# A change to a kernel

A Trainium2 kernel in raw Bass. Each change is traced through the code before it is run; then its result is given, and at the end why.

## The inputs

From the reference program:

~~~python
kernel_name = 'mk_conv_preact_d2_conv_nchw384_34d6cf'
~~~

The reference program's inputs, by name, type and shape:

~~~text
x: float32 [8, 384, 64, 64]
L0_conv_Wq: float32 [384, 384]
L0_conv_bq: float32 [384]
L0_conv_Wk: float32 [384, 384]
L0_conv_bk: float32 [384]
L0_conv_Wv: float32 [384, 384]
L0_conv_bv: float32 [384]
L0_conv_Wfc: float32 [384, 384]
L0_conv_bfc: float32 [384]
L1_conv_fft_filter: float32 [384, 8, 5]
L1_conv_w_in: float32 [384, 384]
L1_conv_w_dw: float32 [384, 1, 3, 3]
L1_conv_w_out: float32 [384, 192]
~~~

## The kernel

This version passes the check below. Parts that the changes do not touch are left out, as marked.

~~~python
import math
import numpy as np
import concourse.bass as bass
from concourse import mybir
from contextlib import ExitStack
B, C, H, W = 8, 384, 64, 64
NTOK = H * W
P = 128
KB = C // P
CHUNK = 512
NCH = NTOK // CHUNK
ROWS = CHUNK // W
TPC = CHUNK // P
NT = NCH * TPC
HEADS, HD = 6, 64
HALF = C // 2
ROT = HALF // 2
GROUP = C // 32
PATCH = 8
HP, WP = H + 2, W + 2
TAPS = 9
GN_EPS = 1e-5
NORM_EPS = 1e-6
THETA = 10000.0
GBLOCKS = [(k, m) for m in range(KB) for k in range(KB) if abs(k - m) <= 1]
# ... lines 26 to 33 left out
    def source_sin(ang):
        s = np.sin(ang)
        return np.concatenate([s[..., nf:], -s[..., :nf]], axis=-1)
# ... lines 37 to 87 left out
def build_program(nc, x, wqkv_t, bqk, bv, wfc_t, bfc, filt, w_in_t, w_dw, w_out_t,
                  cos_h, sin_h, cs_w, mats, gavg, rowpick, out, images=B):
    fp32, fp32r = mybir.dt.float32, mybir.dt.float32r
    ALU, ACT, AX = mybir.AluOpType, mybir.ActivationFunctionType, mybir.AxisListType
    ds = bass.ds
    x_v = x.rearrange("b (k p) (c n) -> b p k c n", p=P, n=CHUNK)
    out_v = out.rearrange("b (k p) (c n) -> b p k c n", p=P, n=CHUNK)
    x1_dram = nc.dram_tensor("x1_scratch", (images, C, NTOK), fp32, kind="Internal").ap()
    x1_v = x1_dram.rearrange("b (k p) (c n) -> b p k c n", p=P, n=CHUNK)
    ctx = ExitStack()
    with ctx:
        def sb(name, shape, dt=fp32):
            return ctx.enter_context(nc.sbuf_tensor(name, shape, dt))
        def sem(name):
            return ctx.enter_context(nc.semaphore(name))
# ... lines 103 to 118 left out
        win_lo = sb("win_lo", [P, KB, C], fp32r)
        wdw = sb("wdw", [P, KB, TAPS])
        wout = sb("wout", [P, 2, C])
        fsel = sb("fsel", [P, C])
        bn_x = sb("bn_x", [P, KB, NCH, 6])
        bn_x1 = sb("bn_x1", [P, KB, NCH, 6])
        mv = sb("mv", [P, 2, KB, 2])
        dev = sb("dev", [P, 2, KB])
        gmean = sb("gmean", [P, 2, KB])
        gvar = sb("gvar", [P, 2, KB])
        gstd = sb("gstd", [P, 2, KB])
        rstd = sb("rstd", [P, 2, KB])
        newt = sb("newt", [P, 2, KB])
        counted = sb("counted", [P, 32])
        ksum = sb("ksum", [P, KB])
        nrm = sb("nrm", [P, TPC * HEADS])
        big = sb("big", [P, KB * HP * WP])
        q_all = big[:, 0:NT * C].rearrange("p (t c) -> p t c", c=C)
        filt_img = big[:, :].rearrange("p (k y z) -> p k y z", k=KB, z=WP)
        xa = sb("xa", [P, 2, KB, CHUNK])
        xr = sb("xr", [P, 2, KB, CHUNK])
        def overlay(*variants):
            made = []
            for variant in variants[:-1]:
                with ExitStack() as inner:
                    made.append([inner.enter_context(nc.sbuf_tensor(n, s, d)) for n, s, d in variant])
            made.append([sb(n, s, d) for n, s, d in variants[-1]])
            return made
        (kvfix, kdiag, kv_t, kbc, mout, qt), (x_hi, x_lo) = overlay(
            [("kvfix", [P, KB, P], fp32), ("kdiag", [P, KB, P], fp32), ("kv_t", [P, KB, P], fp32),
             ("kbc", [P, C], fp32), ("mout", [P, KB, C], fp32), ("qt", [P, 2, KB, CHUNK], fp32)],
            [("x_hi", [P, 2, KB, CHUNK], fp32r), ("x_lo", [P, 2, KB, CHUNK], fp32r)])
        (w_raw, ), (qn, ), (t1, t2, kt), (tb, gb, acc, gel) = overlay(
            [("w_raw", [P, KB, 3 * C], fp32)],
            [("qn", [P, 2, TPC, C], fp32)],
# ... lines 154 to 157 left out
        bank = [ctx.enter_context(nc.psum_tensor(f"bank{j}", [P, 512], fp32)) for j in range(8)]
        KVB = 6
# ... lines 160 to 166 left out
        s_xa = [sem(f"s_xa{j}") for j in range(2)]
        s_xr = [sem(f"s_xr{j}") for j in range(2)]
        s_st = [sem(f"s_st{j}") for j in range(2)]
        s_stat = sem("s_stat")
        s_x1s = sem("s_x1s")
        s_nrm = sem("s_nrm")
# ... lines 173 to 189 left out
        s_qt = sem("s_qt")
        s_out = sem("s_out")
        s_res = sem("s_res")
        s_gs = sem("s_gs")
        s_gp = sem("s_gp")
        s_ga = sem("s_ga")
        s_tm = sem("s_tm")
        s_t = sem("s_t")
        s_dft = sem("s_dft")
        s_f = sem("s_f")
        s_inv = sem("s_inv")
        s_img = sem("s_img")
        s_brd = sem("s_brd")
        s_dw = sem("s_dw")
        s_gel = sem("s_gel")
        s_gate = sem("s_gate")
        s_past = sem("s_past")
        AHEAD = {s_lo: 2, s_xfree: 2, s_rope: 2, s_v: 2, s_kv: 2, s_tp: 6, s_qt: 2, s_res: 6, s_t: 2,
                 s_dft: 2, s_f: 2, s_inv: 2, s_img: 2, s_x1s: 2, s_out: 6, s_elu: 2, s_qn: 1,
                 s_gate: 2, s_st[0]: 16, s_st[1]: 16}
        def steps(eng, total, lo, hi, body):
            for c in range(lo):
                body(c, c // 2, c, c % 2)
            with eng.Fori(0, (hi - lo) // 2) as k:
                for u in range(2):
                    body(k * 2 + (lo + u), k + (lo + u) // 2, None, (lo + u) % 2)
            for c in range(hi, total):
                body(c, c // 2, c, c % 2)
        def within(edge, a, b, off=0):
            return edge is None or a <= edge + off < b
        def chunk_of(view, i, c):
            return view[ds(i, 1), :, :, ds(c, 1), :].rearrange("b p k c n -> (b p) k (c n)")
        SPLIT = [(0, HALF, HD ** -0.5), (HALF, 2 * HALF, 1.0), (2 * HALF, 3 * HALF, HD ** -0.5),
                 (3 * HALF, 4 * HALF, 1.0), (4 * HALF, 6 * HALF, 1.0)]
        NCST = 12
        def by_patches(ap):
            return ap.rearrange("p (r w s) -> p w r s", r=ROWS, s=16)
        block = ctx.enter_context(nc.Block())
        @block.sync
        def _(sp):
            sp.dma_start(w_raw[:, :, :], wqkv_t.rearrange("(k p) n -> p k n", p=P)).then_inc(s_raw, 16)
            for dst, src in ((t_cosh, cos_h), (t_sinh, sin_h), (t_csw, cs_w), (t_mats, mats), (t_gavg, gavg),
                             (t_rowpick, rowpick), (bfc_c, bfc), (wdw, w_dw), (wout, w_out_t)):
                sp.dma_start(dst[:], src).then_inc(s_cst, 16)
            sp.dma_start(bv_bc[:], bv[0:1, :].to_broadcast([P, C])).then_inc(s_cst, 16)
            sp.dma_start(wfc[:], wfc_t.rearrange("(k p) n -> p k n", p=P)).then_inc(s_cst, 16)
            sp.wait_ge(s_init, 1)
            sp.dma_start(fsel[0:filt.shape[0], :], filt).then_inc(s_cst, 16)
            for c in range(NCH):
                if c >= 2:
                    sp.wait_ge(s_stat, c - 1)
                sp.dma_start(xa[:, c % 2], x_v[0, :, :, c, :]).then_inc(s_xa[c % 2], 16)
            sp.wait_ge(s_setup_v, 1)
            sp.dma_start(w_raw[:, :, 0:C], w_in_t.rearrange("(k p) n -> p k n", p=P)).then_inc(s_raw, 16)
            sp.dma_start(w_raw[:, 0, C:3 * C], bqk[0:1, :].to_broadcast([P, 2 * C])).then_inc(s_raw, 16)
            sp.wait_ge(s_stat, NCH)
            def wait(sem, value):
                sp.wait_ge(sem, value)
                sp.sem_inc(s_past, 1)
            with sp.Fori(0, images) as i:
                def load_a(c, h, edge, par):
                    wait(s_lo, i * 16 + c + 1)
                    sp.dma_start(xa[:, par], chunk_of(x_v, i, c)).then_inc(s_xa[par], 16)
                steps(sp, NCH, 0, NCH, load_a)
                wait(s_lo, i * 16 + (NCH + 2))
                def part_b(c, h, edge, par):
                    if within(edge, 0, NCH):
                        wait(s_stat, i * 8 + c + (NCH - 1))
                        sp.dma_start(xa[:, par], chunk_of(x_v, (i + 1) & (images - 1), c)).then_inc(s_xa[par], 16)
                    if within(edge, 0, NCH, -2):
                        wait(s_res, (i * 16 + c) * 3 + 3)
                        sp.dma_start(chunk_of(x1_v, i, c - 2), xr[:, par]).then_inc(s_st[par], 16)
                    if within(edge, 0, NCH):
                        wait(s_x1s, i * 8 + c + 1)
                        wait(s_st[par], (i * 8 + h + 1) * 16)
                        sp.dma_start(xr[:, par], chunk_of(x_v, i, c)).then_inc(s_xr[par], 16)
                steps(sp, NCH + 2, 2, NCH, part_b)
                wait(s_stat, i * 8 + 2 * NCH)
                wait(s_x1s, i * 8 + (NCH + 2))
                def load_c(c, h, par):
                    wait(s_lo, i * 16 + c + (NCH + 1))
                    wait(s_st[par], (i * 8 + h + 2) * 16)
                    sp.dma_start(xa[:, par], chunk_of(x1_v, i, c)).then_inc(s_xa[par], 16)
                load_c(0, 0, 0)
                load_c(1, 0, 1)
                def part_c(c, h, edge, par):
                    if within(edge, 0, NCH, 2):
                        load_c(c + 2, h + 1, par)
                    if within(edge, 0, NCH, -2):
                        wait(s_res, (i * 16 + c + NCH) * 3 + 3)
                        sp.dma_start(chunk_of(out_v, i, c - 2), xr[:, par]).then_inc(s_st[par], 16)
                    if within(edge, 0, NCH):
                        wait(s_st[par], (i * 8 + h + 5) * 16)
                        sp.dma_start(xr[:, par], chunk_of(x1_v, i, c)).then_inc(s_xr[par], 16)
                steps(sp, NCH + 2, 2, NCH - 2, part_c)
            for par in range(2):
                wait(s_st[par], (images * 8 + 1) * 16)
        @block.gpsimd
        def _(gp):
            nc.gpsimd.memset(fsel[:], 0.0)
            nc.gpsimd.memset(ones_f[:], 1.0)
            nc.gpsimd.memset(vt[:, :, :, P:P + 1], 1.0)
            for j, (s, n) in enumerate(AHEAD.items()):
                nc.gpsimd.memset(counted[:, j:j + 1], 0.0).then_inc(s, n)
            nc.gpsimd.memset(counted[:, len(AHEAD):], 0.0).then_inc(s_init, 1)
            def low_part(m, k, par, patches=False):
                if k == 0:
                    gp.wait_ge(s_hi, m + 1)
                dst, src, hi = x_lo[:, par, k], xa[:, par, k], x_hi[:, par, k].bitcast(fp32)
                if patches:
                    dst, hi = (ap.rearrange("p (w r s) -> p w r s", r=ROWS, s=16) for ap in (dst, hi))
                    src = by_patches(src)
                ins = nc.gpsimd.tensor_tensor(dst, src, hi, ALU.subtract)
                if k == KB - 1:
                    ins.then_inc(s_lo, 1)
            def rotated_sum(T, p2):
                gp.wait_ge(s_rope, T + 3)
                a = t1[:, p2].rearrange("p b s (t f) -> p (b s) t f", t=2)
                b = t2[:, p2].rearrange("p b s (t f) -> p (b s) t f", t=2)
                nc.gpsimd.tensor_tensor(a, a, b[:, :, ::-1, :], ALU.add).then_inc(s_add, 1)
            with gp.Fori(0, images) as i:
                for k in range(KB):
                    low_part(i * 16, k, 0)
                rotated_sum(i * NT, 0)
                def part_a(c, h, edge, par):
                    T = (i * 8 + c) * 4
                    for j in range(TPC):
                        if j < KB and within(edge, 0, NCH, 1):
                            low_part(i * 16 + c + 1, j, 1 - par)
                        if j < TPC - 1 or within(edge, 0, NCH, 1):
                            rotated_sum(T + j + 1, (j + 1) % 2)
                steps(gp, NCH, 0, NCH - 2, part_a)
                gp.wait_ge(s_ka, i * 3 + 1)
                gp.sem_inc(s_past, 1)
                def part_b(c, h, edge, par):
                    n = i * 8 + c
                    gp.wait_ge(s_tp, n * 3 + 3)
                    nc.gpsimd.tensor_tensor(qn[:, par], q_all[:, ds(c * 4, 4), :],
                                            kbc[:, :].unsqueeze(1).to_broadcast([P, TPC, C]), ALU.mult)\
                        .then_inc(s_prod, 1)
                steps(gp, NCH, 0, NCH, part_b)
                gp.wait_ge(s_qn, i * NCH + (NCH + 1))
                gp.sem_inc(s_past, 1)
                nc.gpsimd.memset(filt_img[:, :, 0:HP:HP - 1, :], 0.0)
                nc.gpsimd.memset(filt_img[:, :, 1:HP - 1, 0:WP:WP - 1], 0.0).then_inc(s_brd, 1)
                for k in range(KB):
                    low_part(i * 16 + NCH, k, 0, patches=True)
                def part_c(c, h, edge, par):
                    for k in range(KB):
                        low_part(i * 16 + c + (NCH + 1), k, 1 - par, patches=True)
                steps(gp, NCH - 1, 0, NCH - 2, part_c)
        @block.scalar
        def _(act):
            act.wait_ge(s_init, 1)
            def high_part(m, par, patches=False):
                act.wait_ge(s_nrm, m + 1)
                act.wait_ge(s_xfree, m + 1)
                if patches:
                    for k in range(KB):
                        ins = nc.scalar.activation(x_hi[:, par, k].rearrange("p (w r s) -> p w r s", r=ROWS, s=16),
                                                   by_patches(xa[:, par, k]), ACT.Copy)
                else:
                    ins = nc.scalar.activation(x_hi[:, par], xa[:, par], ACT.Copy)
                ins.then_inc(s_hi, 1)
            def tile_a(T, p2):
                act.wait_ge(s_add, T + 1)
                nc.scalar.activation(t2[:, p2], t1[:, p2], ACT.Exp).then_inc(s_exp, 1)
                act.wait_ge(s_qkv, T * 3 + 3)
                act.wait_ge(s_kv, T + 1)
                nc.scalar.activation(vt[:, p2, :, 0:P], bank[3 * p2 + 2][:, 0:C].rearrange("p (k n) -> p k n", k=KB),
                                     ACT.Copy).then_inc(s_v, 1)
                act.wait_ge(s_exp, T * 2 + 1)
                nc.scalar.activation(t1[:, p2], t1[:, p2], ACT.Relu).then_inc(s_exp, 1)
            def group_root(f):
                act.wait_ge(s_gs, f * 10 + 5)
                nc.scalar.activation(gstd[:, :, :], gvar[:, :, :], ACT.Sqrt).then_inc(s_ga, 1)
            group_root(0)
            with act.Fori(0, images) as i:
                high_part(i * 16, 0)
                tile_a(i * NT, 0)
                def part_a(c, h, edge, par):
                    T = (i * 8 + c) * 4
                    for j in range(TPC):
                        if j == 0 and within(edge, 0, NCH, 1):
                            high_part(i * 16 + c + 1, 1 - par)
                        if j < TPC - 1 or within(edge, 0, NCH, 1):
                            tile_a(T + j + 1, (j + 1) % 2)
                steps(act, NCH, 0, NCH - 2, part_a)
                act.wait_ge(s_kp, i * 5 + 1)
                nc.scalar.activation(kbc[:, :], bank[0][:, 0:C], ACT.Copy).then_inc(s_ka, 1)
                act.wait_ge(s_kp, i * 5 + 2)
                nc.scalar.activation(kv_t[:, :, :], bank[1][:, 0:C].rearrange("p (k n) -> p k n", k=KB), ACT.Copy)\
                    .then_inc(s_ka, 1)
                for j in range(KB):
                    act.wait_ge(s_kp, i * 5 + 3 + j)
                    ins = nc.scalar.activation(mout[:, j], bank[2 + j][:, 0:C], ACT.Copy)
                ins.then_inc(s_ka, 1)
                def part_b(c, h, edge, par):
                    n = i * 8 + c
                    act.wait_ge(s_out, (i * 16 + c) * 3 + 3)
                    for j in range(KB):
                        act.wait_ge(s_tp, n * 3 + (j + 7))
                        nc.scalar.activation(qt[:, par, j], bank[(par + j) % 2][:, :], ACT.Copy).then_inc(s_qt, 1)
                steps(act, NCH, 0, NCH, part_b)
                group_root(i + 1)
                def copy_t(T, p2):
                    act.wait_ge(s_tm, T + 1)
                    act.wait_ge(s_dft, T + 1)
                    nc.scalar.activation(tb[:, p2], bank[p2][:, 0:C], ACT.Copy).then_inc(s_t, 1)
                def copy_img(T, c, j):
                    act.wait_ge(s_inv, T + 3)
                    dst = filt_img[:, :, ds(c * ROWS + 1, ROWS), 1 + 16 * j:17 + 16 * j]
                    src = bank[4][:, 0:C].rearrange("p (k r s) -> p k r s", k=KB, s=16)
                    nc.scalar.activation(dst, src, ACT.Copy).then_inc(s_img, 1)
                def gelus(c):
                    n = i * 8 + c
                    act.wait_ge(s_dw, n * 27 + 25)
                    act.wait_ge(s_out, (i * 16 + c) * 3 + 3 * (NCH + 2))
                    nc.scalar.activation(gel[:, 0], acc[:, 0], ACT.Gelu).then_inc(s_gel, 1)
                    act.wait_ge(s_dw, n * 27 + 27)
                    nc.scalar.activation(gel[HD:P, 1], acc[0:HD, 2], ACT.Gelu).then_inc(s_gel, 1)
                high_part(i * 16 + NCH, 0, patches=True)
                def part_c(c, h, edge, par):
                    T = (i * 8 + c) * 4
                    if within(edge, 0, NCH):
                        copy_t(T, 0)
                        copy_t(T + 1, 1)
                        copy_t(T + 2, 0)
                        copy_img(T, c, 0)
                        copy_t(T + 3, 1)
                        copy_img(T + 1, c, 1)
                        if within(edge, 0, NCH, 1):
                            high_part(i * 16 + c + (NCH + 1), 1 - par, patches=True)
                        copy_img(T + 2, c, 2)
                        copy_img(T + 3, c, 3)
                    if within(edge, 0, NCH, -1):
                        gelus(c - 1)
                steps(act, NCH + 1, 1, NCH - 1, part_c)
        @block.vector
        def _(dve):
            dve.wait_ge(s_init, 1)
            nc.vector.tensor_copy(ones_r[:], ones_f[:])
            nc.vector.memset(bn_x1[:], 1.0)
            nc.vector.memset(gvar[:], 1.0)
            dve.wait_ge(s_raw, 16)
            count = [0]
            def link(ins):
                count[0] += 1
                ins.then_inc(s_setup_p, 1)
                dve.wait_ge(s_setup_p, count[0])
            def split(hi, lo, raw, scale):
                link(nc.vector.tensor_scalar(hi, raw, scale, None, ALU.mult))
                return nc.vector.scalar_tensor_tensor(lo, raw, scale, hi.bitcast(fp32), ALU.mult, ALU.subtract)
            for a, b, scale in SPLIT:
                ins = split(w_hi[:, :, a:b], w_lo[:, :, a:b], w_raw[:, :, a:b], scale)
            ins.then_inc(s_setup_v, 1)
            def x_stats(h, par, c):
                dve.wait_ge(s_xa[par], h * 16)
                for k in range(KB):
                    ins = nc.vector.bn_stats(bn_x[:, k, ds(c, 1), :].rearrange("p c s -> p (c s)"), xa[:, par, k])
                ins.then_inc(s_stat, 1)
            for c in range(NCH):
                x_stats(c // 2 + 1, c % 2, c)
            dve.wait_ge(s_raw, 48)
            link(split(win_hi[:], win_lo[:], w_raw[:, :, 0:C], 1.0))
            dve.wait_ge(s_cst, NCST * 16)
            for a, b, scale in SPLIT[:4]:
                hi, raw = qkbias[:, a:b], w_raw[:, 0, C + a:C + b]
                tmp = w_raw[:, 1, C + a:C + b]
                link(split(hi, tmp, raw, scale))
                link(nc.vector.tensor_scalar(tmp, tmp, t_rowpick[:, 1:2], None, ALU.mult))
                ins = nc.vector.scalar_tensor_tensor(hi, hi.bitcast(fp32), t_rowpick[:, 0:1], tmp, ALU.mult, ALU.add)
            ins.then_inc(s_setup_v, 1)
            dve.wait_ge(s_setup_a, 1)
            nc.vector.tensor_copy(fsel[:], bank[0][:, 0:C]).then_inc(s_setup_v, 1)
            def group_norm(f):
                g = f * 10
                def nxt(ins, k):
                    ins.then_inc(s_gs, 1)
                    dve.wait_ge(s_gs, g + k)
                dve.wait_ge(s_stat, f * NCH + NCH)
                dve.wait_ge(s_x1s, f * NCH + 2)
                dve.sem_inc(s_past, 1)
                for s, bn in enumerate((bn_x, bn_x1)):
                    for k in range(KB):
                        ins = nc.vector.bn_aggr(mv[:, s, k], bn[:, k].rearrange("p c s -> p (c s)"))
                nxt(ins, 1)
                dve.wait_ge(s_gp, f * 2 + 1)
                pm = bank[7][:, 0:2 * KB].rearrange("p (m s) -> p s m", s=2)
                nc.vector.tensor_copy(gmean[:, :, :], pm)
                nxt(nc.vector.tensor_tensor(dev[:, :, :], mv[:, :, :, 0], pm, ALU.subtract), 2)
                nxt(nc.vector.tensor_tensor(newt[:, :, :], dev[:, :, :], dev[:, :, :], ALU.mult), 3)
                nxt(nc.vector.tensor_tensor(dev[:, :, :], newt[:, :, :], mv[:, :, :, 1], ALU.add), 4)
                dve.wait_ge(s_gp, f * 2 + 2)
                nxt(nc.vector.tensor_scalar(gvar[:, :, :], pm, GN_EPS, None, ALU.add), 5)
                dve.wait_ge(s_ga, f + 1)
                nxt(nc.vector.reciprocal(rstd[:, :, :], gstd[:, :, :]), 6)
                nxt(nc.vector.tensor_tensor(newt[:, :, :], rstd[:, :, :], rstd[:, :, :], ALU.mult), 7)
                nxt(nc.vector.tensor_tensor(newt[:, :, :], newt[:, :, :], gvar[:, :, :], ALU.mult), 8)
                nxt(nc.vector.tensor_scalar(newt[:, :, :], newt[:, :, :], -0.5, 1.5, ALU.mult, ALU.add), 9)
                nxt(nc.vector.tensor_tensor(rstd[:, :, :], rstd[:, :, :], newt[:, :, :], ALU.mult), 10)
            group_norm(0)
            def normalise(s, loads, par):
                dve.wait_ge(s_xa[par], loads * 16)
                for k in range(KB):
                    ins = nc.vector.tensor_scalar(xa[:, par, k], xa[:, par, k], gmean[:, s, k:k + 1],
                                                  rstd[:, s, k:k + 1], ALU.subtract, ALU.mult)
                ins.then_inc(s_nrm, 1)
            def rope(T, tile, p2):
                wide = [P, 2, ROT, 2]
                dve.wait_ge(s_elu, T + 1)
                tabs = [(t_cosh[:, ds(tile, 1), :].rearrange("p a f -> p (a f)"),
                         t_sinh[:, ds(tile, 1), :].rearrange("p a f -> p (a f)")),
                        (t_csw[:, 0, :], t_csw[:, 1, :])]
                for b in range(2):
                    dve.wait_ge(s_qkv, T * 3 + (b + 1))
                    src = bank[3 * p2 + b][:, 0:C].rearrange("p (s f r) -> p s f r", s=2, r=2)
                    for dst, tab in zip((t1, t2), tabs[b]):
                        ins = nc.vector.tensor_tensor(dst[:, p2, b].rearrange("p s (f r) -> p s f r", r=2), src,
                                                      tab.unsqueeze(1).unsqueeze(3).to_broadcast(wide), ALU.mult)
                ins.then_inc(s_rope, 1)
            def elu(T, tile, p2):
                dve.wait_ge(s_exp, T * 2 + 2)
                dve.wait_ge(s_kv, T + 1)
                qdst = q_all[:, ds(tile, 1), :].rearrange("p a (b f) -> p (a b) f", b=2)
                for s, dst in enumerate((qdst, kt[:, p2].rearrange("p (b f) -> p b f", b=2))):
                    ins = nc.vector.scalar_tensor_tensor(dst, t2[:, p2, :, s], 1.0, t1[:, p2, :, s], ALU.min, ALU.add)
                ins.then_inc(s_elu, 1)
            with dve.Fori(0, images) as i:
                normalise(0, i * 12 + 5, 0)
                rope(i * NT, 0, 0)
                def part_a(c, h, edge, par):
                    T = (i * 8 + c) * 4
                    if within(edge, 0, NCH, 1):
                        normalise(0, i * 12 + 5 + h + par, 1 - par)
                    for j in range(TPC):
                        if j < TPC - 1 or within(edge, 0, NCH, 1):
                            rope(T + j + 1, c * 4 + (j + 1), (j + 1) % 2)
                        elu(T + j, c * 4 + j, j % 2)
                steps(dve, NCH, 0, NCH - 2, part_a)
                kvp = bank[KVB][:, 0:KB * (P + 1)].rearrange("p (k n) -> p k n", k=KB)
                dve.wait_ge(s_kv, i * NT + (NT + 2))
                nc.vector.tensor_copy(ksum[:, :], kvp[:, :, P]).then_inc(s_kd, 1)
                dve.wait_ge(s_kd, i * 4 + 1)
# ... lines 534 to 536 left out
                for j in range(KB):
                    ins = nc.vector.scalar_tensor_tensor(kvfix[:, j], bv_bc[:, j * P:(j + 1) * P], ksum[:, j:j + 1],
                                                         kvp[:, j, 0:P], ALU.mult, ALU.add)
                ins.then_inc(s_kd, 1)
                dve.wait_ge(s_kd, i * 4 + 3)
                nc.vector.tensor_tensor(kvfix[:, :, :], kvfix[:, :, :], headmask.unsqueeze(1).to_broadcast([P, KB, P]),
                                        ALU.mult).then_inc(s_kd, 1)
                def divide_q(c, par):
                    n = i * 8 + c
                    by_head = qn[:, par].rearrange("p t (h d) -> p (t h) d", d=HD)
                    dve.wait_ge(s_prod, n + 1)
                    dve.wait_ge(s_qn, n + 1)
                    nc.vector.tensor_reduce(nrm[:, :], by_head, AX.X, ALU.add).then_inc(s_nd, 1)
                    dve.wait_ge(s_nd, n * 3 + 1)
                    nc.vector.tensor_scalar(nrm[:, :], nrm[:, :], NORM_EPS, None, ALU.add).then_inc(s_nd, 1)
                    dve.wait_ge(s_nd, n * 3 + 2)
                    nc.vector.reciprocal(nrm[:, :], nrm[:, :]).then_inc(s_nd, 1)
                    dve.wait_ge(s_nd, n * 3 + 3)
                    nc.vector.tensor_tensor(by_head, q_all[:, ds(c * 4, 4), :].rearrange("p t (h d) -> p (t h) d", d=HD),
                                            nrm[:, :].unsqueeze(2).to_broadcast([P, TPC * HEADS, HD]), ALU.mult)\
                        .then_inc(s_qn, 1)
                def residual(r, loads, par, bias):
                    dve.wait_ge(s_xr[par], loads * 16)
                    for m in range(KB):
                        dve.wait_ge(s_out, r * 3 + (m + 7))
                        ps = bank[2 + 3 * par + m if bias else 5 + m][:, :]
                        if bias:
                            ins = nc.vector.scalar_tensor_tensor(xr[:, par, m], ps, bfc_c[:, m:m + 1], xr[:, par, m],
                                                                 ALU.add, ALU.add)
                        else:
                            ins = nc.vector.tensor_tensor(xr[:, par, m], ps, xr[:, par, m], ALU.add)
                        ins.then_inc(s_res, 1)
                divide_q(0, 0)
                def part_b(c, h, edge, par):
                    if within(edge, 0, NCH, 1):
                        divide_q(c + 1, 1 - par)
                    if within(edge, 0, NCH, -1):
                        residual(i * 16 + c - 1, i * 8 + h + par, 1 - par, True)
                    if within(edge, 0, NCH):
                        x_stats(i * 12 + 9 + h, par, c)
                    if within(edge, 0, NCH, -1):
                        dve.wait_ge(s_res, (i * 16 + c) * 3 + 6)
                        for k in range(KB):
                            ins = nc.vector.bn_stats(bn_x1[:, k, ds(c - 1, 1), :].rearrange("p c s -> p (c s)"),
                                                     xr[:, 1 - par, k])
                        ins.then_inc(s_x1s, 1)
                steps(dve, NCH + 1, 1, NCH - 1, part_b)
                group_norm(i + 1)
                def times_filter(T, p2):
                    dve.wait_ge(s_dft, T + 3)
                    dve.wait_ge(s_inv, T + 1)
                    nc.vector.tensor_tensor(gb[:, p2], bank[2 + p2][:, 0:C], fsel[:, :], ALU.mult).then_inc(s_f, 1)
                ORDER = [(dy, dx) for dy in (-1, 0, 1) for dx in (-1, 0, 1)]
                def depthwise(c, q0, q1):
                    n = i * 8 + c
                    for q in range(q0, q1):
                        (dy, dx), k = ORDER[q // KB], q % KB
                        src = filt_img[:, k, ds(c * ROWS + (1 + dy), ROWS), 1 + dx:1 + dx + W]
                        tap = wdw[:, k, q // KB:q // KB + 1]
                        dst = acc[:, k].rearrange("p (r s) -> p r s", s=W)
                        if q < KB:
                            if q > 0:
                                dve.wait_ge(s_gate, n * 2 + q)
                            ins = nc.vector.tensor_scalar(dst, src, tap, None, ALU.mult)
                        else:
                            dve.wait_ge(s_dw, n * 27 + (q - KB + 1))
                            ins = nc.vector.scalar_tensor_tensor(dst, src, tap, dst, ALU.mult, ALU.add)
                        ins.then_inc(s_dw, 1)
                def gate(c, m):
                    n = i * 8 + c
                    dve.wait_ge(s_dw, n * 27 + 27)
                    dve.wait_ge(s_gel, n * 2 + (m + 1))
                    a, b = (0, 1) if m == 0 else (HD, 2)
                    nc.vector.tensor_tensor(gel[a:P, m], gel[a:P, m], acc[a:P, b], ALU.mult).then_inc(s_gate, 1)
                normalise(1, i * 12 + 13, 0)
                dve.wait_ge(s_brd, i + 1)
                def part_c(c, h, edge, par):
                    T = (i * 8 + c) * 4
                    tile, conv = within(edge, 0, NCH), within(edge, 0, NCH, -1)
                    if tile:
                        times_filter(T, 0)
                    if within(edge, 0, NCH, -2):
                        gate(c - 2, 1)
                    if conv:
                        dve.wait_ge(s_img, i * NT + (c * 4 + 2))
                        depthwise(c - 1, 0, 6)
                    if tile:
                        times_filter(T + 1, 1)
                        if within(edge, 0, NCH, 1):
                            normalise(1, i * 12 + 13 + h + par, 1 - par)
                    if conv:
                        depthwise(c - 1, 6, 12)
                    if tile:
                        times_filter(T + 2, 0)
                    if conv:
                        depthwise(c - 1, 12, 18)
                    if tile:
                        times_filter(T + 3, 1)
                    if within(edge, 0, NCH, -2):
                        residual(i * 16 + c + (NCH - 2), i * 8 + 4 + h, par, False)
                    if conv:
                        if tile:
                            dve.wait_ge(s_img, T + 6)
                        depthwise(c - 1, 18, 27)
                        gate(c - 1, 0)
                steps(dve, NCH + 2, 2, NCH - 2, part_c)
        @block.tensor
        def _(pe):
            pe.wait_ge(s_init, 1)
            pe.wait_ge(s_cst, NCST * 16)
            nc.tensor.matmul(bank[0][:, 0:C], sel, fsel[:, :], start=True, stop=True).then_inc(s_setup_a, 1)
            def group_avg(f):
                for step, (wait, src) in enumerate(((1, lambda k: mv[:, :, k, 0]), (4, lambda k: dev[:, :, k]))):
                    pe.wait_ge(s_gs, f * 10 + wait)
                    for m in range(KB):
                        ks = [k for k, mm in GBLOCKS if mm == m]
                        for k in ks:
                            ins = nc.tensor.matmul(bank[7][:, 2 * m:2 * m + 2], t_gavg[:, GBLOCKS.index((k, m)), :], src(k),
                                                   start=(k == ks[0]), stop=(k == ks[-1]))
                    ins.then_inc(s_gp, 1)
            group_avg(0)
            pe.wait_ge(s_setup_v, 3)
            def split_product(dst, hi, lo, whi, wlo, first=True, last=True):
                pairs = [(hi(k), w) for k in range(KB) for w in (whi(k), wlo(k))] + [(lo(k), whi(k)) for k in range(KB)]
                for q, (a, b) in enumerate(pairs):
                    ins = nc.tensor.matmul(dst, a, b, start=first and q == 0, stop=last and q == len(pairs) - 1)
                return ins
            def project(T, m, par, j):
# ... lines 665 to 670 left out
                for b in range(3):
# ... lines 672 to 677 left out
                    ins.then_inc(s_qkv, 1)
            def add_kv(T, j, first=False, last=False, frees=False):
                pe.wait_ge(s_elu, T + 3)
                pe.wait_ge(s_v, T + 3)
                p2 = j % 2
                for k in range(KB):
                    ins = nc.tensor.matmul(bank[KVB][:, k * (P + 1):(k + 1) * (P + 1)], kt[:, p2, k * P:(k + 1) * P],
                                           vt[:, p2, k, :], start=(first and k == 0), stop=last, skip_group_check=True)
                    if frees and k == 0:
                        ins.then_inc(s_xfree, 1)
                ins.then_inc(s_kv, 1)
            with pe.Fori(0, images) as i:
                pe.wait_ge(s_res, i * 48 + 6)
                pe.wait_ge(s_img, i * NT + 2)
                pe.wait_ge(s_f, i * NT + 2)
                pe.wait_ge(s_t, i * NT + 2)
                project(i * NT, i * 16, 0, 0)
                project(i * NT + 1, i * 16, 0, 1)
                def part_a(c, h, edge, par):
                    T = (i * 8 + c) * 4
# ... lines 698 to 720 left out
                def transpose_q(c, par):
                    n = i * 8 + c
                    pe.wait_ge(s_qn, n + 2)
                    for j in range(KB):
                        pe.wait_ge(s_qt, n * 3 + (j + 1))
                        for u in range(TPC):
                            ins = nc.tensor.transpose(bank[(par + j) % 2][:, u * P:(u + 1) * P],
                                                      qn[:, par, u, j * P:(j + 1) * P], ident)
                        ins.then_inc(s_tp, 1)
                transpose_q(0, 0)
                def part_b(c, h, edge, par):
                    r = (i * 16 + c) * 3
                    for m in range(KB):
                        if m == KB - 1 and within(edge, 0, NCH, 1):
                            transpose_q(c + 1, 1 - par)
                        pe.wait_ge(s_res, r + (m + 1))
                        for j in range(KB):
                            if m == 0:
                                pe.wait_ge(s_qt, (i * 8 + c) * 3 + (j + 3))
                            ins = nc.tensor.matmul(bank[2 + 3 * par + m][:, :], mout[:, j, m * P:(m + 1) * P],
                                                   qt[:, par, j], start=(j == 0), stop=(j == KB - 1))
                        ins.then_inc(s_out, 1)
                steps(pe, NCH, 0, NCH - 2, part_b)
                group_avg(i + 1)
                pe.wait_ge(s_res, i * 48 + (3 * NCH + 6))
                def t_tile(T, m, par, j):
                    p2 = j % 2
                    pe.wait_ge(s_hi, m + 1)
                    pe.wait_ge(s_lo, m + 3)
                    pe.wait_ge(s_t, T + 1)
                    pix = slice(j * P, (j + 1) * P)
                    split_product(bank[p2][:, 0:C], lambda k: x_hi[:, par, k, pix], lambda k: x_lo[:, par, k, pix],
                                  lambda k: win_hi[:, k], lambda k: win_lo[:, k]).then_inc(s_tm, 1)
                def dft_tile(T, j, frees=False):
                    p2 = j % 2
                    pe.wait_ge(s_t, T + 3)
                    pe.wait_ge(s_f, T + 1)
                    nc.tensor.matmul(bank[2 + p2][:, 0:C], phi, tb[:, p2], start=True, stop=True).then_inc(s_dft, 1)
                def inverse_tile(T, j, frees=False):
                    p2 = j % 2
                    pe.wait_ge(s_f, T + 3)
                    pe.wait_ge(s_img, T + 2)
                    for k in range(KB):
                        ins = nc.tensor.matmul(bank[4][:, k * P:(k + 1) * P], gb[:, p2, k * P:(k + 1) * P], phi_t,
                                               start=True, stop=True)
                        if frees and k == 0:
                            ins.then_inc(s_xfree, 1)
                    ins.then_inc(s_inv, 1)
                def out_block(c, m, par):
                    pe.wait_ge(s_gate, (i * 8 + c) * 2 + 4)
                    pe.wait_ge(s_res, (i * 16 + c + NCH) * 3 + (m + 4))
                    dst = bank[5 + m][:, :]
                    nc.tensor.matmul(dst, wout[:, 0, m * P:(m + 1) * P], gel[:, 0], start=True, stop=False)
                    nc.tensor.matmul(dst, wout[HD:P, 1, m * P:(m + 1) * P], gel[HD:P, 1], start=False, stop=True)\
                        .then_inc(s_out, 1)
                def part_c(c, h, edge, par):
                    T = (i * 8 + c) * 4
                    m = i * 16 + c + NCH
                    tile, prod = within(edge, 0, NCH), within(edge, 0, NCH, -2)
                    if tile:
                        t_tile(T, m, par, 0)
                        t_tile(T + 1, m, par, 1)
                        dft_tile(T, 0)
                        t_tile(T + 2, m, par, 2)
                        dft_tile(T + 1, 1)
                        inverse_tile(T, 0)
                    if prod:
                        out_block(c - 2, 0, par)
                    if tile:
                        t_tile(T + 3, m, par, 3)
                        dft_tile(T + 2, 2)
                        inverse_tile(T + 1, 1, frees=True)
                    if prod:
                        out_block(c - 2, 1, par)
                    if tile:
                        dft_tile(T + 3, 3)
                        inverse_tile(T + 2, 2)
                        inverse_tile(T + 3, 3)
                    if prod:
                        out_block(c - 2, 2, par)
                steps(pe, NCH + 2, 2, NCH, part_c)
def kernel(x, L0_conv_Wq, L0_conv_bq, L0_conv_Wk, L0_conv_bk, L0_conv_Wv, L0_conv_bv, L0_conv_Wfc, L0_conv_bfc,
# ... lines 803 to 830 left out
    aps = {k: nc.dram_tensor(k, v.shape, mybir.dt.from_np(v.dtype), kind="ExternalInput").ap() for k, v in arrays.items()}
    out = nc.dram_tensor("out", (images, C, NTOK), mybir.dt.float32, kind="ExternalOutput").ap()
# ... lines 833 to 836 left out
~~~

## The check

Each version is built for the chip and then run in the instruction-level simulator with its race detector on. The run must end, and the outputs must be finite and agree with the reference within bounds. A version can fail by a data race, a semaphore race, a deadlock, NaN or inf, wrong values, a read of memory that it has not written, or a refusal by the build. The simulator fills memory that was never written with NaN and refuses most reads of bytes that still belong to an earlier tile.

## Change 1, to the kernel above

~~~diff
--- before.py
+++ after.py
@@ -129,6 +129,7 @@
         gstd = sb("gstd", [P, 2, KB])
         rstd = sb("rstd", [P, 2, KB])
         newt = sb("newt", [P, 2, KB])
+        shift = sb("shift", [P, 2, KB])
         counted = sb("counted", [P, 32])
         ksum = sb("ksum", [P, KB])
         nrm = sb("nrm", [P, TPC * HEADS])
@@ -200,6 +201,7 @@
         s_inv = sem("s_inv")
         s_img = sem("s_img")
         s_brd = sem("s_brd")
+        s_tap = sem("s_tap")
         s_dw = sem("s_dw")
         s_gel = sem("s_gel")
         s_gate = sem("s_gate")
@@ -341,6 +343,12 @@
         @block.scalar
         def _(act):
             act.wait_ge(s_init, 1)
+            def normalise(m, loads, par):
+                act.wait_ge(s_xa[par], loads * 16)
+                for k in range(KB):
+                    ins = nc.scalar.activation(xa[:, par, k], xa[:, par, k], ACT.Identity, bias=shift[:, 1, k:k + 1],
+                                               scale=rstd[:, 1, k:k + 1])
+                ins.then_inc(s_nrm, 1)
             def high_part(m, par, patches=False):
                 act.wait_ge(s_nrm, m + 1)
                 act.wait_ge(s_xfree, m + 1)
@@ -361,7 +369,7 @@
                 act.wait_ge(s_exp, T * 2 + 1)
                 nc.scalar.activation(t1[:, p2], t1[:, p2], ACT.Relu).then_inc(s_exp, 1)
             def group_root(f):
-                act.wait_ge(s_gs, f * 10 + 5)
+                act.wait_ge(s_gs, f * 11 + 5)
                 nc.scalar.activation(gstd[:, :, :], gvar[:, :, :], ACT.Sqrt).then_inc(s_ga, 1)
             group_root(0)
             with act.Fori(0, images) as i:
@@ -401,30 +409,55 @@
                     dst = filt_img[:, :, ds(c * ROWS + 1, ROWS), 1 + 16 * j:17 + 16 * j]
                     src = bank[4][:, 0:C].rearrange("p (k r s) -> p k r s", k=KB, s=16)
                     nc.scalar.activation(dst, src, ACT.Copy).then_inc(s_img, 1)
-                def gelus(c):
+                def gelu(c, m):
                     n = i * 8 + c
-                    act.wait_ge(s_dw, n * 27 + 25)
-                    act.wait_ge(s_out, (i * 16 + c) * 3 + 3 * (NCH + 2))
-                    nc.scalar.activation(gel[:, 0], acc[:, 0], ACT.Gelu).then_inc(s_gel, 1)
-                    act.wait_ge(s_dw, n * 27 + 27)
-                    nc.scalar.activation(gel[HD:P, 1], acc[0:HD, 2], ACT.Gelu).then_inc(s_gel, 1)
+                    act.wait_ge(s_dw, n * 24 + (22 + 2 * m))
+                    if m == 0:
+                        act.wait_ge(s_out, (i * 16 + c) * 3 + 3 * (NCH + 2))
+                        nc.scalar.activation(gel[:, 0], acc[:, 0], ACT.Gelu).then_inc(s_gel, 1)
+                    else:
+                        nc.scalar.activation(gel[HD:P, 1], acc[0:HD, 2], ACT.Gelu).then_inc(s_gel, 1)
+                def first_tap(c, k):
+                    if k == 0:
+                        act.wait_ge(s_img, (i * 8 + c) * 4 + 6)
+                        act.wait_ge(s_gel, (i * 8 + c) * 2 + 1)
+                    else:
+                        act.wait_ge(s_gate, (i * 8 + c) * 2 + k)
+                    nc.scalar.activation(acc[:, k].rearrange("p (r s) -> p r s", s=W),
+                                         filt_img[:, k, ds(c * ROWS, ROWS), 0:W], ACT.Copy, scale=wdw[:, k, 0:1])\
+                        .then_inc(s_tap, 1)
+                act.wait_ge(s_gs, (i + 1) * 11 + 11)
+                act.wait_ge(s_brd, i + 1)
+                act.sem_inc(s_past, 1)
+                normalise(i * 16 + NCH, i * 12 + 13, 0)
                 high_part(i * 16 + NCH, 0, patches=True)
                 def part_c(c, h, edge, par):
                     T = (i * 8 + c) * 4
-                    if within(edge, 0, NCH):
+                    tile, conv, gated = (within(edge, 0, NCH, -d) for d in range(3))
+                    if tile:
                         copy_t(T, 0)
                         copy_t(T + 1, 1)
+                    if gated:
+                        gelu(c - 2, 0)
+                    if conv:
+                        first_tap(c - 1, 0)
+                    if gated:
+                        gelu(c - 2, 1)
+                    if conv:
+                        first_tap(c - 1, 1)
+                        first_tap(c - 1, 2)
+                    if tile:
                         copy_t(T + 2, 0)
                         copy_img(T, c, 0)
                         copy_t(T + 3, 1)
+                        if within(edge, 0, NCH, 1):
+                            normalise(i * 16 + c + (NCH + 1), i * 12 + 13 + h + par, 1 - par)
                         copy_img(T + 1, c, 1)
                         if within(edge, 0, NCH, 1):
                             high_part(i * 16 + c + (NCH + 1), 1 - par, patches=True)
                         copy_img(T + 2, c, 2)
                         copy_img(T + 3, c, 3)
-                    if within(edge, 0, NCH, -1):
-                        gelus(c - 1)
-                steps(act, NCH + 1, 1, NCH - 1, part_c)
+                steps(act, NCH + 2, 2, NCH - 2, part_c)
         @block.vector
         def _(dve):
             dve.wait_ge(s_init, 1)
@@ -463,7 +496,7 @@
             dve.wait_ge(s_setup_a, 1)
             nc.vector.tensor_copy(fsel[:], bank[0][:, 0:C]).then_inc(s_setup_v, 1)
             def group_norm(f):
-                g = f * 10
+                g = f * 11
                 def nxt(ins, k):
                     ins.then_inc(s_gs, 1)
                     dve.wait_ge(s_gs, g + k)
@@ -488,6 +521,7 @@
                 nxt(nc.vector.tensor_tensor(newt[:, :, :], newt[:, :, :], gvar[:, :, :], ALU.mult), 8)
                 nxt(nc.vector.tensor_scalar(newt[:, :, :], newt[:, :, :], -0.5, 1.5, ALU.mult, ALU.add), 9)
                 nxt(nc.vector.tensor_tensor(rstd[:, :, :], rstd[:, :, :], newt[:, :, :], ALU.mult), 10)
+                nxt(nc.vector.scalar_tensor_tensor(shift[:, :, :], gmean[:, :, :], -1.0, rstd[:, :, :], ALU.mult, ALU.mult), 11)
             group_norm(0)
             def normalise(s, loads, par):
                 dve.wait_ge(s_xa[par], loads * 16)
@@ -555,9 +589,9 @@
                     nc.vector.tensor_tensor(by_head, q_all[:, ds(c * 4, 4), :].rearrange("p t (h d) -> p (t h) d", d=HD),
                                             nrm[:, :].unsqueeze(2).to_broadcast([P, TPC * HEADS, HD]), ALU.mult)\
                         .then_inc(s_qn, 1)
-                def residual(r, loads, par, bias):
+                def residual(r, loads, par, bias, blocks=range(KB)):
                     dve.wait_ge(s_xr[par], loads * 16)
-                    for m in range(KB):
+                    for m in blocks:
                         dve.wait_ge(s_out, r * 3 + (m + 7))
                         ps = bank[2 + 3 * par + m if bias else 5 + m][:, :]
                         if bias:
@@ -590,25 +624,21 @@
                 def depthwise(c, q0, q1):
                     n = i * 8 + c
                     for q in range(q0, q1):
-                        (dy, dx), k = ORDER[q // KB], q % KB
+                        (dy, dx), k = ORDER[1 + q // KB], q % KB
                         src = filt_img[:, k, ds(c * ROWS + (1 + dy), ROWS), 1 + dx:1 + dx + W]
-                        tap = wdw[:, k, q // KB:q // KB + 1]
+                        tap = wdw[:, k, 1 + q // KB:2 + q // KB]
                         dst = acc[:, k].rearrange("p (r s) -> p r s", s=W)
                         if q < KB:
-                            if q > 0:
-                                dve.wait_ge(s_gate, n * 2 + q)
-                            ins = nc.vector.tensor_scalar(dst, src, tap, None, ALU.mult)
+                            dve.wait_ge(s_tap, n * 3 + (k + 1))
                         else:
-                            dve.wait_ge(s_dw, n * 27 + (q - KB + 1))
-                            ins = nc.vector.scalar_tensor_tensor(dst, src, tap, dst, ALU.mult, ALU.add)
-                        ins.then_inc(s_dw, 1)
+                            dve.wait_ge(s_dw, n * 24 + (q - KB + 1))
+                        nc.vector.scalar_tensor_tensor(dst, src, tap, dst, ALU.mult, ALU.add).then_inc(s_dw, 1)
                 def gate(c, m):
                     n = i * 8 + c
-                    dve.wait_ge(s_dw, n * 27 + 27)
+                    dve.wait_ge(s_dw, n * 24 + 24)
                     dve.wait_ge(s_gel, n * 2 + (m + 1))
                     a, b = (0, 1) if m == 0 else (HD, 2)
                     nc.vector.tensor_tensor(gel[a:P, m], gel[a:P, m], acc[a:P, b], ALU.mult).then_inc(s_gate, 1)
-                normalise(1, i * 12 + 13, 0)
                 dve.wait_ge(s_brd, i + 1)
                 def part_c(c, h, edge, par):
                     T = (i * 8 + c) * 4
@@ -618,27 +648,26 @@
                     if within(edge, 0, NCH, -2):
                         gate(c - 2, 1)
                     if conv:
-                        dve.wait_ge(s_img, i * NT + (c * 4 + 2))
-                        depthwise(c - 1, 0, 6)
+                        depthwise(c - 1, 0, 5)
                     if tile:
                         times_filter(T + 1, 1)
-                        if within(edge, 0, NCH, 1):
-                            normalise(1, i * 12 + 13 + h + par, 1 - par)
                     if conv:
-                        depthwise(c - 1, 6, 12)
+                        depthwise(c - 1, 5, 10)
                     if tile:
                         times_filter(T + 2, 0)
                     if conv:
-                        depthwise(c - 1, 12, 18)
+                        depthwise(c - 1, 10, 15)
                     if tile:
                         times_filter(T + 3, 1)
                     if within(edge, 0, NCH, -2):
-                        residual(i * 16 + c + (NCH - 2), i * 8 + 4 + h, par, False)
+                        residual(i * 16 + c + (NCH - 2), i * 8 + 4 + h, par, False, blocks=(0, 1))
                     if conv:
                         if tile:
                             dve.wait_ge(s_img, T + 6)
-                        depthwise(c - 1, 18, 27)
+                        depthwise(c - 1, 15, 24)
                         gate(c - 1, 0)
+                    if within(edge, 0, NCH, -2):
+                        residual(i * 16 + c + (NCH - 2), i * 8 + 4 + h, par, False, blocks=(2,))
                 steps(dve, NCH + 2, 2, NCH - 2, part_c)
         @block.tensor
         def _(pe):
@@ -647,7 +676,7 @@
             nc.tensor.matmul(bank[0][:, 0:C], sel, fsel[:, :], start=True, stop=True).then_inc(s_setup_a, 1)
             def group_avg(f):
                 for step, (wait, src) in enumerate(((1, lambda k: mv[:, :, k, 0]), (4, lambda k: dev[:, :, k]))):
-                    pe.wait_ge(s_gs, f * 10 + wait)
+                    pe.wait_ge(s_gs, f * 11 + wait)
                     for m in range(KB):
                         ks = [k for k, mm in GBLOCKS if mm == m]
                         for k in ks:
~~~

### Trace

1. The hunks in order:
- `shift` [P, 2, KB]: 24 bytes per partition of new SBUF.
- `s_tap`: a new semaphore.
- Scalar gains its own `normalise`, on `xa`, `shift`, `rstd`, `s_xa`, `s_nrm`.
- `group_root` uses `f * 11`.
- `gelus` becomes `gelu(c, m)`; `first_tap` is added, on `acc`, `filt_img`, `wdw`, `s_img`, `s_gel`, `s_gate`, `s_tap`. Scalar gets prefix waits on `s_gs`, `s_brd`.
- Scalar `part_c` is reordered and runs NCH + 2 trips.
- `group_norm` steps by 11 and writes `shift`.
- `residual` takes `blocks`.
- `depthwise` does 24 taps instead of 27; `gate` counts 24; the vector `normalise(1, ...)` calls and one `s_img` wait go away.
- `group_avg` uses `f * 11`.

2. `shift` and the `s_gs` counts. `group_norm(f)` now makes 11 increments, each followed by its wait. At `g = f * 11`, the tensor engine waits g+1 and g+4, scalar waits g+5, and scalar waits `(i + 1) * 11 + 11` before part C. For i=0 the targets are 12, 15, 16 and 22; `group_norm(0)` ends at 11 and `group_norm(1)` at 22. Is `shift` written before scalar reads it? Increment 22 is attached to the write of `shift`, so that wait closes it. The value is -mean*rstd, and `rstd*x + shift` equals the old (x-mean)*rstd. Its inputs are SBUF tensors of equal shape.

3. The moved `normalise`. The Trainium skill's ScalarE page gives `func(scale * in + bias)` with [128,1] pointers, so the operands are legal. For i=0, `s_xa[0]` receives 4 initial loads, 4 from `load_a`, 4 from `part_b`, then one from `load_c`: 13. The call uses `i * 12 + 13`. At c=0 the next call has h=0, par=0, giving 13 on parity 1, also right. `s_nrm` holds 8 from part A; the new increment makes 9, and `high_part(8, 0)` waits m+1 = 9. Could the two engines that increment `s_nrm` overlap? Scalar first passes `s_gs` 22, which vector raises after its part A increments. Closed.

4. Buffer reuse around that call. `x_hi` shares space with `kvfix`, `mout` and `qt`. Vector raised `s_gs` 22 only after `s_gp`, which the tensor engine increments in `group_avg(1)`, behind its part B matmuls. Scalar's write of `x_hi` therefore stays behind those reads. The `xa` slot is reloaded only after `s_lo`, which follows `s_hi`, which follows `s_nrm`.

5. Scalar `part_c` at c=0, i=0. The call is `steps(act, NCH + 2, 2, NCH - 2, part_c)`, so c=0 and c=1 are peeled with `edge = c`. At c=0, `tile` is true; conv tests 0 <= -1 and gated tests 0 <= -2, both false. The trip issues four `copy_t` and four `copy_img`. `s_img` starts at 2 from `AHEAD` and reaches 6. `normalise` and `high_part` for chunk 1 are issued. No `gelu` is issued.

6. Scalar at c=1. `tile` is true, conv tests 0 <= 0 < 8 and is true, gated tests 0 <= -1 and is false. The order is `copy_t(4, 0)`, `copy_t(5, 1)`, then `first_tap(0, 0)`. Its waits are:
- `act.wait_ge(s_img, (i * 8 + c) * 4 + 6)` = 6, met by step 5.
- `act.wait_ge(s_gel, (i * 8 + c) * 2 + 1)` = 1.
What is `s_gel` here? Its printed increments are the two in `gelu`. It is not a key of `AHEAD`, so it has no head start. The first `gelu(0, 0)` on scalar's stream is under `if gated`, at c=2, behind this wait.

7. Could `s_gel` have a base that the omitted lines give? The untouched `s_gel` wait in `gate` is `n * 2 + (m + 1)`: 1 for chunk 0, m=0. In the passing version `gelus(0)` supplies exactly that 1. An initial 1 would let the gate read `gel` before it is written. The printed counts thus fit a base of 0, and the omitted regions named seem to be mainly part A, declarations and setup helpers.

8. Test the same wait on a middle chunk, n=4. Before `first_tap` for it, `gelu` of chunk 3, m=0 makes the count 2*3+1 = 7. The wait asks for 9, the completion of `gelu` for chunk 4 itself. That `gelu` waits `s_dw` at n*24+22, and `depthwise` waits `s_tap` at n*3+1, which only `first_tap` for chunk 4 raises. The target is circular for every chunk, not merely at the first.

9. The other engines at the stall. Vector at c=1 reaches `depthwise(0, 0, 5)` with `s_tap >= 1` and stops. The tensor engine stops once it needs further `s_f`, `s_t` or `s_img`. None of them increments `s_gel`. ScalarE is strict FIFO by the Trainium skill's TensorE page, so nothing behind the wait can pass it.

10. Remaining places. `depthwise` uses `ORDER[1 + q // KB]`, so it covers taps 1 to 8 in 24 steps; q=21 is the last step of k=0, and `gelu` m=0 waits 22, m=1 waits 24. Tap 0 is (-1, -1): rows from `c * ROWS`, columns `0:W`, which `first_tap` addresses. Its `s_gate` waits n*2+1 and n*2+2 stand for the gates of chunk n-1 with the base of 2: n=1, k=1 needs 3, which is `gate(0, 0)`. Vector keeps `dve.wait_ge(s_img, T + 6)` before q=15, where dy=1 begins. `residual` with blocks (0, 1) then (2,) keeps the order of `s_res` increments. The bottom-row reads and `s_brd` are covered.

11. Does anything fail before c=1 of part C? The earlier changed accesses are the `shift` write, the new `normalise` and the count changes, closed in steps 2 to 4. The 24 bytes of growth are small. The first certain failure is the `s_gel >= 1` wait in `first_tap(0, 0)`, where scalar waits for an increment that stands later in its own stream. The forecast is a hang on every schedule.

Verdict before the run: it deadlocks (chance of passing: 3 in 100).

### Result

The version deadlocked.

~~~text
DeadlockException: Deadlock detected!
simulate(): machine quiescent with 13 timeline(s) still parked — deadlock:
  Core 0: ACT waits for an instruction of its own.
  The program has branches, so an instruction said to be still to come may never run.
  Core 0: ACT is stuck at I-1319 (Activation, kernel.py:426): s_gel (Sem148) is 0 and must be >= 1. ACT I-1400 (Activation, kernel.py:417) would add 1, but comes 37 instructions after this wait, on the same engine; 11 more instructions would add to it.
  Core 0: PL is stuck at I-783 (TensorTensor, kernel.py:304): s_hi (Sem116) is 10 and must be >= 11. ACT I-812 (Activation, kernel.py:360) adds 1 on each pass of its loop, and A
~~~

## Trying a fix

Steps 6 and 8 found it: the message's ACT I-1319 waits in `first_tap` for `s_gel` >= 1 at count 0, and I-1400 is the `gelu` behind it. A base of 2 makes the target mean the preceding chunk's `gelu`; `gate` must move by 2. The PL line is cut.

~~~diff
--- before.py
+++ after.py
@@ -209,5 +209,5 @@
         AHEAD = {s_lo: 2, s_xfree: 2, s_rope: 2, s_v: 2, s_kv: 2, s_tp: 6, s_qt: 2, s_res: 6, s_t: 2,
                  s_dft: 2, s_f: 2, s_inv: 2, s_img: 2, s_x1s: 2, s_out: 6, s_elu: 2, s_qn: 1,
-                 s_gate: 2, s_st[0]: 16, s_st[1]: 16}
+                 s_gate: 2, s_gel: 2, s_st[0]: 16, s_st[1]: 16}
         def steps(eng, total, lo, hi, body):
             for c in range(lo):
@@ -637,5 +637,5 @@
                     n = i * 8 + c
                     dve.wait_ge(s_dw, n * 24 + 24)
-                    dve.wait_ge(s_gel, n * 2 + (m + 1))
+                    dve.wait_ge(s_gel, n * 2 + (m + 3))
                     a, b = (0, 1) if m == 0 else (HD, 2)
                     nc.vector.tensor_tensor(gel[a:P, m], gel[a:P, m], acc[a:P, b], ALU.mult).then_inc(s_gate, 1)
~~~

With base 2, `first_tap(0, 0)` passes at once; for chunk n the target 2n+1 is reached by `gelu` m=0 of chunk n-1, the last reader of `acc[:, 0]`. `gate` still waits for its own `gelu` at 2n+3 or 2n+4. `counted` has 32 columns for 21 keys. The gate, residual and image waits form no printed cycle. The remaining risk is a hidden fault in the first tap or the moved normalisation, which weighs modestly. Chance of passing: 84 in 100.

The patched version passed the check.

The run confirms that the base of 2 and the shifted `gate` wait remove the cycle, and that the first tap and the moved normalisation agree with the reference in the simulator; the patched version was not run on a chip. The patch cures the fault. Every part of the change stays, and no overlap is given up. The two hunks were tested only together. The printed lines show no other wait on `s_gel` to mend.

## Why change 1 failed

The rule comes from the code and the message: a wait cannot be met by an increment behind it on an in-order queue. Before the change, the printed waits on `s_gel` were only those of the vector engine's `gate`, each for a GELU of its own chunk, so a start of 0 was right.

A chip would hang too (not run): the waits are the program's own, and the Trainium skill's TensorE page calls ScalarE strict FIFO.

The trace in hindsight. Steps 5, 6 and 8 decided it, and they hold. The result settles step 7's doubt about a hidden start value, since the message gives 0; that step leaned partly on a guess about the left-out lines, though the lines that create `s_gel` and list `AHEAD` are printed. Step 5's `high_part` for chunk 1 agrees with the `s_hi` count of 10. Step 10's close on the bottom rows and `s_brd` was brief, but the patched version keeps those lines and passes. The trace named no second fault, and the run showed none.

To carry over. When a buffer's first write moves to the engine that also reads the buffer's previous contents, check which chunk's increment each new reuse wait names given the semaphore's start value, and, where the same engine makes that increment, whether it stands earlier in the stream. If the start value is shifted to fit, every other wait on that semaphore that must keep naming the same increment needs the same shift.
